# A change to a kernel

A Trainium2 kernel in Tile. Each change is traced through the code before it is run; then its result is given, and at the end why.

## The inputs

The reference program's inputs, by name, type and shape:

~~~text
x: float32 [64, 32, 256]
itok_B_1_198: int32 [64]
itok_B_0_7: int32 [64]
itok_B_0_6: int32 [64]
itok_B_0_15: int32 [64]
L0_cond_weights: float32 [200, 32, 32]
L0_attn_Wq: float32 [2048, 256]
L0_attn_Wk: float32 [2048, 256]
L0_attn_Wv: float32 [2048, 256]
L0_attn_Wg: float32 [2048, 256]
L0_attn_Wo: float32 [256, 2048]
L0_attn_Ws1: float32 [16, 256]
L0_attn_Ws2: float32 [1024, 16]
L0_attn_bs2: float32 [1024]
L0_attn_g_norm_weight: float32 [128]
L0_cond2_Wg: float32 [256, 1024]
L0_cond2_Wu: float32 [256, 1024]
L0_cond2_Wd: float32 [1024, 256]
L0_cond2_Ag: float32 [8, 256, 16]
L0_cond2_Bg: float32 [8, 16, 1024]
L0_cond2_Au: float32 [8, 256, 16]
L0_cond2_Bu: float32 [8, 16, 1024]
L0_cond2_Ad: float32 [8, 1024, 16]
L0_cond2_Bd: float32 [8, 16, 256]
L0_ffn_w1: float32 [682, 256]
L0_ffn_w3: float32 [682, 256]
L0_ffn_w2: float32 [256, 682]
L1_cond_W: float32 [256, 256]
L1_cond_A: float32 [8, 16, 256]
L1_cond_Bm: float32 [8, 256, 16]
L1_cond_scalings: float32 [8]
L1_attn_W_qkv: float32 [256, 768]
L1_attn_b_qkv: float32 [768]
L1_attn_W_dense: float32 [256, 256]
L1_attn_b_dense: float32 [256]
L1_cond2_W: float32 [16, 256, 256]
L1_cond2_b: float32 [16, 256]
L1_ffn_w_gate_up: float32 [1408, 256]
L1_ffn_w_down: float32 [256, 704]
~~~

## The kernel

This version passes the check below. Parts that the changes do not touch are left out, as marked.

~~~python
from contextlib import ExitStack
import numpy as np
import concourse.bass as bass
import concourse.tile as tile
from concourse import mybir
from concourse._compat import with_exitstack
F32 = mybir.dt.float32
I32 = mybir.dt.int32
AF = mybir.ActivationFunctionType
ALU = mybir.AluOpType
AX = mybir.AxisListType
P = 128
B = 64
T = 32
D = 256
NG = 16
ROUND = 12582912.0
_CONST = {}
_NCONST = 0
for _name, _n in (
    ("ident", 128), ("tri", 128), ("pair", 64), ("pair_scaled", 64), ("cos", 32), ("sin", 32), ("cos4", 4),
    ("sin4", 4), ("causal", 32), ("blk4", 4), ("adapter", 1), ("p_mod32", 1), ("p", 1),
# ... lines 23 to 26 left out
_IDX = {"cond_tok": (0, 16), "lora": (16, 80), "lora2": (80, 144), "expert": (144, 208), "expert_tok": (208, 224)}
def _constants():
# ... lines 29 to 31 left out
    def put(name, a):
        lo, hi = _CONST[name]
        c[:, lo:hi] = np.asarray(a, f).reshape(P, hi - lo)
    same = p[:, None] // T == p[None, :] // T
    tri = (same & (p[:, None] <= p[None, :])).astype(f)
    put("ident", np.eye(P))
    put("tri", tri)
    pair = tri[:64, :64]
    put("pair", np.concatenate([pair, pair], 0))
    put("pair_scaled", np.concatenate([pair, pair], 0) * f(128 ** -0.5))
    t = np.arange(T, dtype=f)
    inv = f(1.0) / f(10000.0) ** (np.arange(0, 128, 2, dtype=f) / f(128))
# ... lines 44 to 56 left out
    put("head2", (p[:, None] // 16 % 2 == np.arange(2)[None, :]))
    return c
@with_exitstack
def mk_kernel(
# ... lines 61 to 69 left out
):
    nc = tc.nc
    MULT, ADD, SUB, MAX, MIN = ALU.mult, ALU.add, ALU.subtract, ALU.max, ALU.min
    keep = ctx.enter_context(tc.tile_pool(name="keep", bufs=1))
    psum = ctx.enter_context(tc.tile_pool(name="psum", bufs=8, space=bass.MemoryType.PSUM))
    def bank():
        return psum.tile([P, 512], F32, tag="ps", name="ps")
    ct = keep.tile([P, _NCONST], F32, tag="ct", name="ct")
    nc.sync.dma_start(out=ct, in_=consts)
    it = keep.tile([P, 224], I32, tag="it", name="it")
    nc.sync.dma_start(out=it, in_=idxs)
    def const(name):
        lo, hi = _CONST[name]
        return ct[:, lo:hi]
    ident = const("ident")
    xq = []
    for q in range(8):
        t = keep.tile([P, 2, D], F32, tag=f"x{q}", name=f"x{q}")
# ... lines 88 to 92 left out
    scal = keep.tile([P, 1], F32, tag="scal", name="scal")
    nc.sync.dma_start(out=scal, in_=lscal)
    gnwt = keep.tile([P, 1], F32, tag="gnwt", name="gnwt")
    nc.sync.dma_start(out=gnwt, in_=gnw)
    ones = keep.tile([P, P], F32, tag="ones", name="ones")
    nc.gpsimd.memset(ones, 1.0)
    mhalf = keep.tile([P, 8], F32, tag="mhalf", name="mhalf")
    nc.gpsimd.memset(mhalf, -0.5)
    itf = keep.tile([P, 224], F32, tag="itf", name="itf")
    nc.vector.tensor_copy(itf, it)
    def idx(name, of=itf):
        lo, hi = _IDX[name]
        return of[:, lo:hi]
    cidx = keep.tile([P, NG], I32, tag="cidx", name="cidx")
    nc.vector.tensor_scalar(cidx, idx("cond_tok"), 32.0, const("p_mod32"), MULT, ADD)
    eidx = keep.tile([P, B], I32, tag="eidx", name="eidx")
    nc.vector.tensor_scalar(eidx, idx("expert"), 128.0, const("p"), MULT, ADD)
    m7 = keep.tile([P, B], F32, tag="m7", name="m7")
    nc.vector.tensor_scalar(m7, idx("lora"), const("adapter"), None, ALU.is_equal)
    m6 = keep.tile([P, B], F32, tag="m6", name="m6")
    nc.vector.tensor_scalar(m6, idx("lora2"), const("adapter"), scal, ALU.is_equal, MULT)
    slots = ctx.enter_context(tc.tile_pool(name="slots", bufs=10))
    def slot(name, shape):
        return slots.tile(shape, F32, tag="slot", name=name)
    kept = ctx.enter_context(tc.tile_pool(name="kept", bufs=1))
    f1 = kept.tile([P, 2, 768], F32, tag="f1", name="f1")
    f3 = kept.tile([P, 2, 768], F32, tag="f3", name="f3")
    f2w = kept.tile([P, 6, D], F32, tag="f2w", name="f2w")
    f13 = kept.tile([P, 2, P], F32, tag="f13", name="f13")
    guT = kept.tile([P, 2, 1408], F32, tag="guT", name="guT")
    dnT = kept.tile([P, 6, D], F32, tag="dnT", name="dnT")
    def largest(s, r, v):
        nc.vector.tensor_reduce(s, v, AX.X, MAX, apply_absolute_value=True)
        nc.vector.tensor_scalar(s, s, 1.0 / 127.0, 1e-8, MULT, MAX)
        nc.vector.reciprocal(r, s)
    def rounded(v, s, r):
        nc.vector.tensor_scalar(v, v, r, ROUND, MULT, ADD)
        nc.vector.tensor_scalar(v, v, ROUND, 127.0, SUB, MIN)
        nc.vector.tensor_scalar(v, v, -127.0, s, MAX, MULT)
    def prepare(pool):
        for t, src in ((f1, f1T), (f3, f3T), (f2w, f2T)):
            nc.scalar.dma_start(out=t, in_=src.rearrange("(c p) f -> p c f", p=P))
        nc.gpsimd.memset(dnT[:64, 5, :], 0.0)
        rows = [(wgu[k * P : (k + 1) * P, :], D) for k in range(11)]
        rows += [(wdown[k * P : (k + 1) * P, :], 704) for k in range(2)]
        tiles = {}
        def load_row(k):
            if k < len(rows):
                src, n = rows[k]
                t = pool.tile([P, n], F32, tag=f"row{n}", name=f"row{n}")
                nc.scalar.dma_start(out=t, in_=src)
                tiles[k] = t
        for t in (f1, f3, f2w):
            flat = t.rearrange("p c f -> p (c f)")
            part = pool.tile([P, 1], F32, tag="part", name="part")
            yield
            nc.vector.tensor_reduce(part, flat, AX.X, ADD, apply_absolute_value=True)
            yield
            ps = bank()
            nc.tensor.matmul(ps[:, :1], lhsT=ones, rhs=part, start=True, stop=True)
            s = pool.tile([P, 1], F32, tag="tsc", name="tsc")
            nc.vector.tensor_scalar(s, ps[:, :1], 1.0 / (682 * 256), None, MULT)
            r = pool.tile([P, 1], F32, tag="trc", name="trc")
            nc.vector.reciprocal(r, s)
            for lo in (0, 768):
                v = flat[:, lo : lo + 768]
# ... lines 159 to 163 left out
        for i, t in enumerate((f1, f3)):
            nc.gpsimd.tensor_copy(f13[:, :, i * 64 : (i + 1) * 64], t[:, :, 640:704])
        load_row(0)
        load_row(1)
        for k, (_, n) in enumerate(rows):
            t = tiles.pop(k)
            s = pool.tile([P, 1], F32, tag="qs", name="qs")
            r = pool.tile([P, 1], F32, tag="qr", name="qr")
# ... lines 172 to 175 left out
            if k < 11:
                ps = bank()
                for c in range(2):
                    nc.tensor.transpose(ps[:, c * P : (c + 1) * P], t[:, c * P : (c + 1) * P], ident)
                nc.scalar.copy(
                    guT[:, :, k * P : (k + 1) * P], ps[:, :D].rearrange("p (c f) -> p c f", c=2)
                )
            else:
                cols = slice((k - 11) * P, (k - 10) * P)
                ps, p5 = bank(), bank()
                for c in range(4):
                    nc.tensor.transpose(ps[:, c * P : (c + 1) * P], t[:, c * P : (c + 1) * P], ident)
                nc.tensor.transpose(p5[:, :P], t[:, 512:640], ident)
                nc.tensor.transpose(p5[:, P : 2 * P], t[:, 576:704], ident)
                nc.scalar.copy(dnT[:, 0:4, cols], ps.rearrange("p (c f) -> p c f", c=4))
                nc.scalar.copy(dnT[:, 4, cols], p5[:, :P])
                nc.scalar.copy(dnT[64:, 5, cols], p5[64:, P : 2 * P])
            load_row(k + 2)
    with ExitStack() as s1:
        p1 = s1.enter_context(tc.tile_pool(name="p1", bufs=1))
        work = s1.enter_context(tc.tile_pool(name="work", bufs=2))
        preparing = prepare(s1.enter_context(tc.tile_pool(name="rows", bufs=2)))
        weights = {}
        def load_weights(hq):
            got = []
            for name, src in (("wq", wqT), ("wk", wkT), ("wv", wvT), ("wg", wgT)):
                t = slot(name, [P, 2, 512])
                cols = slice(hq * 512, (hq + 1) * 512)
                if name in ("wv", "wg"):
                    nc.sync.dma_start(out=t, in_=src[:, cols].rearrange("(c p) f -> p c f", p=P))
                else:
                    for c in range(2):
                        halves = src[c * P : (c + 1) * P, cols].rearrange(
                            "p (h half r) -> p half h r", h=4, half=2
                        )
                        for half in range(2):
                            nc.sync.dma_start(
                                out=t[:, c, half * 256 : (half + 1) * 256].rearrange(
                                    "p (h r) -> p h r", h=4
                                ),
                                in_=halves[:, half, :, :],
                            )
                got.append(t)
            t = slot("wo", [P, 4, D])
            nc.sync.dma_start(
                out=t, in_=woT[hq * 512 : (hq + 1) * 512, :].rearrange("(h p) m -> p h m", p=P)
            )
            nc.vector.tensor_scalar(t, t, gnwt, None, MULT)
            weights[hq] = (*got, t)
        ws1c = p1.tile([P, 2, 16], F32, tag="ws1c", name="ws1c")
        nc.sync.dma_start(out=ws1c, in_=ws1T.rearrange("(c p) r -> p c r", p=P))
        ws1 = p1.tile([P, 2, 4, 32], F32, tag="ws1", name="ws1")
        nc.vector.memset(ws1, 0.0)
        for i in range(4):
            nc.vector.tensor_copy(ws1[:, :, i, :16], ws1c)
        ws2 = p1.tile([P, 1024], F32, tag="ws2", name="ws2")
        for i in range(4):
            nc.sync.dma_start(out=ws2[32 * i : 32 * i + 17, :], in_=ws2T)
        load_weights(0)
        load_weights(1)
        cwt = p1.tile([P, NG, T], F32, tag="cwt", name="cwt")
        for g in range(NG):
            nc.gpsimd.indirect_dma_start(
                out=cwt[:, g, :], out_offset=None, in_=condw,
                in_offset=bass.IndirectOffsetOnAxis(ap=cidx[:, g : g + 1], axis=0),
            )
        hsT = []
        for q in range(4):
            t = p1.tile([P, 2, 512], F32, tag=f"hsT{q}", name=f"hsT{q}")
            banks = [bank(), bank()]
            for gi in range(4):
                g = q * 4 + gi
                w4 = work.tile([P, 4, T], F32, tag="w4", name="w4")
                nc.vector.tensor_tensor(
                    w4,
                    cwt[:, g, :].unsqueeze(1).to_broadcast([P, 4, T]),
                    const("blk4").unsqueeze(2).to_broadcast([P, 4, T]),
                    MULT,
                )
                for c in range(2):
                    nc.tensor.matmul(
                        banks[c][:, gi * P : (gi + 1) * P],
                        lhsT=xg[g][:, c * P : (c + 1) * P],
                        rhs=w4.rearrange("p a b -> p (a b)"),
                        start=True, stop=True,
                    )
            for c in range(2):
                nc.scalar.copy(t[:, c, :], banks[c])
            hsT.append(t)
        rT = []
        for q in range(4):
            t = p1.tile([P, 512], F32, tag=f"rT{q}", name=f"rT{q}")
            ps = bank()
            for c in range(2):
# ... lines 270 to 272 left out
                )
            nc.scalar.activation(t, ps, AF.Identity, bias=const("row16"))
            rT.append(t)
        cosb = const("cos").unsqueeze(1).to_broadcast([P, 16, T])
        sinb = const("sin").unsqueeze(1).to_broadcast([P, 16, T])
        steps = [(hq, q) for hq in range(4) for q in range(8)]
        state = [{} for _ in steps]
        def at(i):
            hq, q = steps[i]
            return hq, q, weights[hq], hsT[q // 2], (q % 2) * 256, state[i]
        def project_qk(i, which, pr):
            hq, q, w, hs, lo, s = at(i)
            wt = w[0 if which == "q" else 1]
            ps = bank()
            for half in range(2):
                for c in range(2):
                    nc.tensor.matmul(
                        ps[:, half * 256 : (half + 1) * 256],
                        lhsT=wt[:, c, half * 256 + pr * P : half * 256 + (pr + 1) * P],
                        rhs=hs[:, c, lo : lo + 256], start=(c == 0), stop=(c == 1),
                    )
            a = work.tile([P, 2, 256], F32, tag="ra", name="ra")
            b = work.tile([P, 2, 256], F32, tag="rb", name="rb")
            def by_t(ap):
                return ap.rearrange("p (b t) -> p b t", t=T)
            nc.vector.tensor_tensor(by_t(a.rearrange("p h t -> p (h t)")), by_t(ps), cosb, MULT)
            nc.vector.tensor_tensor(by_t(b.rearrange("p h t -> p (h t)")), by_t(ps), sinb, MULT)
            t = work.tile([P, 2, 256], F32, tag=f"{which}T", name=f"{which}T", bufs=2)
            nc.gpsimd.tensor_tensor(t[:, 0, :], a[:, 0, :], b[:, 1, :], SUB)
            nc.gpsimd.tensor_tensor(t[:, 1, :], a[:, 1, :], b[:, 0, :], ADD)
            s[which, pr] = t
        def project_vg(i, which):
            hq, q, w, hs, lo, s = at(i)
            wt = w[2 if which == "v" else 3]
            for gi in range(2):
                ps = bank()
                for c in range(2):
                    nc.tensor.matmul(
                        ps, lhsT=hs[:, c, lo + gi * P : lo + (gi + 1) * P], rhs=wt[:, c, :],
                        start=(c == 0), stop=(c == 1),
                    )
                t = work.tile([P, 512], F32, tag=which, name=which, bufs=4)
                if which == "v":
                    nc.scalar.copy(t, ps)
                else:
                    nc.scalar.activation(t, ps, AF.Silu)
                s[which, gi] = t
        E32 = float(np.exp(np.float32(32.0)))
        def slots_exp(i):
            hq, q, w, hs, lo, s = at(i)
            r = rT[q // 2]
            es = work.tile([P, 4, 256], F32, tag="es", name="es")
            banks = [bank(), bank()]
            for major in range(2):
                for i in range(2):
                    rows = slice(32 * i, 32 * i + 17)
                    if major == 0:
                        l, m = r[rows, lo + i * P : lo + (i + 1) * P], ws2[rows, hq * 256 : (hq + 1) * 256]
                    else:
                        c0 = hq * 256 + i * P
                        l, m = ws2[rows, c0 : c0 + P], r[rows, lo : lo + 256]
                    nc.tensor.matmul(
                        banks[i][:, major * 256 : (major + 1) * 256], lhsT=l, rhs=m, start=True, stop=True
                    )
            for i in range(2):
                nc.scalar.activation(es[:, i::2, :], banks[i].rearrange("p (k m) -> p k m", k=2), AF.Exp)
            flat = es.rearrange("p k m -> p (k m)")
            nc.vector.tensor_scalar(flat, flat, E32, 1.0 / E32, MIN, MAX)
            s["es"] = es
        def cumsum(i):
            s = state[i]
            ps = bank()
            for gi in range(2):
                nc.tensor.matmul(
                    ps[:, gi * 256 : (gi + 1) * 256], lhsT=const("tri"), rhs=s["es"][:, gi, :],
                    start=True, stop=True,
                )
            t = work.tile([P, 512], F32, tag="enz", name="enz")
            nc.vector.reciprocal(t, ps)
            s["enz"] = t
        def scores(i):
            s = state[i]
            banks = [bank(), bank()]
            for gi in range(2):
                for pr in range(2):
                    k = gi * 2 + pr
                    for half in range(2):
                        for e in range(2):
                            r = slice(64 * e, 64 * e + 64)
                            for bp in range(2):
                                tok = slice(gi * P + bp * 64, gi * P + bp * 64 + 64)
                                nc.tensor.matmul(
                                    banks[e][64 * bp : 64 * bp + 64, k * 64 : (k + 1) * 64],
                                    lhsT=s["k", pr][r, half, tok], rhs=s["q", pr][r, half, tok],
                                    start=(half == 0), stop=(half == 1),
                                )
            aT = work.tile([P, 2, 4, 64], F32, tag="aT", name="aT", bufs=1)
            for e in range(2):
                nc.vector.tensor_tensor(
                    aT[:, e, :, :], banks[e][:, :256].rearrange("p (k t) -> p k t", k=4),
                    const("pair_scaled").unsqueeze(1).to_broadcast([P, 4, 64]), MULT,
                )
            s["aT"] = aT
        def halves(product):
            for h in range(4):
                for bp in range(2):
                    for gi in range(2):
                        at = bp ^ gi
                        product(gi, h, slice(64 * at, 64 * at + 64))
        def attend(i):
            s = state[i]
            banks = [bank(), bank()]
            def product(gi, h, r):
                nc.tensor.matmul(
                    banks[gi][r, h * 64 : (h + 1) * 64], lhsT=s["aT"][r, h % 2, gi * 2 + h // 2, :],
                    rhs=s["es"][r, gi, h * 64 : (h + 1) * 64], start=True, stop=True,
                )
            halves(product)
            ok = work.tile([P, 8, 64], F32, tag="ok", name="ok", bufs=1)
            for gi in range(2):
                nc.vector.tensor_tensor(
                    ok[:, gi * 4 : (gi + 1) * 4, :].rearrange("p h m -> p (h m)"), banks[gi][:, :256],
                    s["enz"][:, gi * 256 : (gi + 1) * 256], MULT,
                )
            nmx = work.tile([P, 8], F32, tag="nmx", name="nmx")
            nc.vector.tensor_reduce(nmx, ok, AX.X, MAX, negate=True)
            qv = work.tile([P, 8, 64], F32, tag="qv", name="qv", bufs=1)
            rs = work.tile([P, 8], F32, tag="rs", name="rs")
            for k in range(8):
                nc.scalar.activation(
                    qv[:, k, :], ok[:, k, :], AF.Exp, bias=nmx[:, k : k + 1],
                    accum_out=rs[:, k : k + 1],
                )
            s["qv"], s["rs"] = qv, rs
        def weigh(i):
            s = state[i]
            qe = work.tile([P, 512], F32, tag="qe", name="qe", bufs=1)
            nc.gpsimd.tensor_tensor(qe, s["qv"].rearrange("p h m -> p (h m)"), s["enz"], MULT)
            e2 = work.tile([P, 8], F32, tag="e2", name="e2")
            nc.vector.scalar_tensor_tensor(e2, s["rs"], 1e-5, s["rs"], MULT, MULT)
            s["qe"], s["e2"] = qe, e2
        def turn_qe(i):
            s = state[i]
            ps = bank()
            for k in range(4):
                nc.tensor.transpose(
                    ps[:, k * P : (k + 1) * P], s["qe"][:, k * P : (k + 1) * P], ident
                )
            t = work.tile([P, 4, P], F32, tag="qeT", name="qeT", bufs=1)
            nc.scalar.copy(t.rearrange("p k t -> p (k t)"), ps)
            s["qeT"] = t
        def mix(i):
            s = state[i]
            banks = [bank(), bank()]
            for k in range(4):
                gi, pr = k // 2, k % 2
                for odd in range(2):
                    r = slice(odd * 64, odd * 64 + 64)
                    for bp in range(2):
                        t = slice(bp * 64, bp * 64 + 64)
                        nc.tensor.matmul(
                            banks[odd][t, k * 64 : (k + 1) * 64],
                            lhsT=s["es"][r, 2 + pr, gi * P + bp * 64 : gi * P + bp * 64 + 64],
                            rhs=s["qeT"][r, k, t], start=True, stop=True,
                        )
            w2T = work.tile([P, 2, 4, 64], F32, tag="w2T", name="w2T", bufs=1)
            for odd in range(2):
                nc.vector.tensor_tensor(
                    w2T[:, odd, :, :], banks[odd][:, :256].rearrange("p (k t) -> p k t", k=4),
                    const("pair").unsqueeze(1).to_broadcast([P, 4, 64]), MULT,
                )
            s["w2T"] = w2T
        def values(i):
            s = state[i]
            f = work.tile([P, 8], F32, tag="f", name="f")
            s["f"] = f
            po = [bank(), bank()]
            def product(gi, h, r):
                nc.tensor.matmul(
                    po[gi][r, h * P : (h + 1) * P], lhsT=s["w2T"][r, h % 2, gi * 2 + h // 2, :],
                    rhs=s["v", gi][r, h * P : (h + 1) * P], start=True, stop=True,
                )
            halves(product)
            for gi in range(2):
                s["po", gi] = po[gi]
            for gi in range(2):
                for h in range(4):
                    sq = work.tile([P, P], F32, tag="sq", name="sq", bufs=1)
                    nc.scalar.activation(
                        sq, s["po", gi][:, h * P : (h + 1) * P], AF.Square,
                        accum_out=f[:, gi * 4 + h : gi * 4 + h + 1],
                    )
        def norm(i):
            s = state[i]
            nc.vector.scalar_tensor_tensor(s["f"], s["f"], 1.0 / P, s["e2"], MULT, ADD)
            f2 = work.tile([P, 8], F32, tag="f2", name="f2")
            nc.gpsimd.tensor_tensor(f2, s["f"], mhalf, ALU.pow)
            for gi in range(2):
                og = work.tile([P, 4, P], F32, tag="og", name="og")
                for h in range(4):
                    k = gi * 4 + h
                    nc.vector.scalar_tensor_tensor(
                        og[:, h, :], s["po", gi][:, h * P : (h + 1) * P], f2[:, k : k + 1],
                        s["g", gi][:, h * P : (h + 1) * P], MULT, MULT,
                    )
                s["og", gi] = og
        def turn_og(i):
            s = state[i]
            for gi in range(2):
                ps = bank()
                for h in range(4):
                    nc.tensor.transpose(ps[:, h * P : (h + 1) * P], s["og", gi][:, h, :], ident)
                t = work.tile([P, 4, P], F32, tag="ogT", name="ogT")
                nc.scalar.copy(t.rearrange("p h t -> p (h t)"), ps)
                s["ogT", gi] = t
        def leave(i):
            hq, q, w, hs, lo, s = at(i)
            ps = bank()
            for gi in range(2):
                for h in range(4):
                    nc.tensor.matmul(
                        ps[:, gi * D : (gi + 1) * D], lhsT=s["ogT", gi][:, h, :], rhs=w[4][:, h, :],
                        start=(h == 0), stop=(h == 3),
                    )
            xf = xq[q].rearrange("p g f -> p (g f)")
            nc.vector.tensor_tensor(xf, ps, xf, ADD)
            s.clear()
        def turn(n):
            def on(i, f, *a):
                if 0 <= i < len(steps):
                    f(i, *a)
            def ahead():
                if 2 <= n < len(steps):
                    next(preparing, None)
            on(n, scores)
            on(n - 1, mix)
            on(n + 1, project_qk, "q", 0)
            on(n + 1, project_qk, "k", 0)
            on(n - 1, values)
            on(n, attend)
            on(n + 1, project_qk, "q", 1)
            on(n + 1, project_qk, "k", 1)
            on(n, weigh)
            ahead()
            on(n + 1, slots_exp)
            on(n, project_vg, "v")
            on(n - 1, norm)
            on(n, project_vg, "g")
            ahead()
            on(n + 1, cumsum)
            on(n - 1, turn_og)
            on(n, turn_qe)
            on(n - 1, leave)
            ahead()
        for n in range(-1, len(steps) + 1):
            turn(n)
            if n in (8, 16):
                load_weights(n // 8 + 1)
        for _ in preparing:
            pass
    w = ctx.enter_context(tc.tile_pool(name="w", bufs=1))
    big = ctx.enter_context(tc.tile_pool(name="big", bufs=1))
    work = ctx.enter_context(tc.tile_pool(name="work2", bufs=2))
    def load(to, src):
        nc.sync.dma_start(out=to, in_=src)
        return to
    def load_w(name, shape, src):
        return load(w.tile(shape, F32, tag=name, name=name), src)
    adapters = slot("adapters", [P, 1024])
    agau = adapters[:, :512].rearrange("p (i c r) -> p i c r", i=2, c=2)
    with nc.allow_non_contiguous_dma(reason="ranks of an adapter"):
        load(agau[:, 0, :, :], ag.rearrange("(c p) r -> p c r", p=P))
        load(agau[:, 1, :, :], au.rearrange("(c p) r -> p c r", p=P))
    cgt, cut = [], []
    def load_gate_up(half):
        for to, name, src in ((cgt, "cgt", cg), (cut, "cut", cu)):
            to.append(load(
                slot(f"{name}{half}", [P, 2, 512]),
                src[:, half * 512 : (half + 1) * 512].rearrange("(c p) f -> p c f", p=P),
            ))
    load_gate_up(0)
# ... lines 554 to 556 left out
    adt = slot("adt", [P, 8, P])
    with nc.allow_non_contiguous_dma(reason="ranks of an adapter"):
        load(adt, ad.rearrange("(c p) r -> p c r", p=P))
    cdt = [
# ... lines 561 to 573 left out
    vb = w.tile([P, 2, 8, 2, 32], F32, tag="vb", name="vb")
    nc.gpsimd.memset(vb.rearrange("p g i e d -> p (g i e d)"), 0.0)
    chunks = [{} for _ in range(8)]
    def two(ap):
        return ap.rearrange("p (g f) -> p g f", g=2)
    def turned(of, name, pool, bufs=None, groups=(0, 1), to=None):
        ps = bank()
        for gi in groups:
            for c in range(2):
                nc.tensor.transpose(
                    ps[:, c * 256 + gi * P : c * 256 + (gi + 1) * P], of(gi, c), ident
                )
        t = pool.tile([P, 2, 256], F32, tag=name, name=name, bufs=bufs) if to is None else to
        cols = slice(groups[0] * P, (groups[-1] + 1) * P)
        nc.scalar.copy(t[:, :, cols], ps.rearrange("p (c t) -> p c t", c=2)[:, :, cols])
        return t
    def of_batch(m, ch):
        return m[:, ch * 8 : ch * 8 + 8].unsqueeze(2).to_broadcast([P, 8, T])
    def by_batch(ap):
        return ap.rearrange("p (b t) -> p b t", t=T)
    def tokens_in(ch):
        c = chunks[ch]
        c["xT"] = turned(lambda gi, k: xq[ch][:, gi, k * P : (k + 1) * P], "xT", big, 2)
    def adapters_in(ch):
        c = chunks[ch]
        ps = bank()
# ... lines 600 to 605 left out
        u = big.tile([P, 2, 256], F32, tag="u", name="u")
# ... lines 607 to 611 left out
        c["hT"] = big.tile([P, 8, 256], F32, tag="hT", name="hT")
    def gate_up(ch, k):
        c = chunks[ch]
        cols = slice(k * P, (k + 1) * P)
        part = slice(k % 4 * P, (k % 4 + 1) * P)
        ps = bank()
        for i, (wt, bt) in enumerate(((cgt[k // 4], bgt), (cut[k // 4], but))):
            o = ps[:, i * 256 : (i + 1) * 256]
            for j in range(2):
                nc.tensor.matmul(o, lhsT=wt[:, j, part], rhs=c["xT"][:, j, :], start=(j == 0), stop=False)
            nc.tensor.matmul(o, lhsT=bt[:, cols], rhs=c["u"][:, i, :], start=False, stop=True)
        sg = work.tile([P, 256], F32, tag="sg", name="sg")
        nc.scalar.activation(sg, ps[:, :256], AF.Silu)
        nc.vector.tensor_tensor(c["hT"][:, k, :], ps[:, 256:], sg, MULT)
    def down_adapters(ch):
        c = chunks[ch]
        ps = bank()
        for k in range(8):
            nc.tensor.matmul(
                ps[:, :256], lhsT=adt[:, k, :], rhs=c["hT"][:, k, :], start=(k == 0), stop=(k == 7)
            )
        ud = big.tile([P, 256], F32, tag="ud", name="ud")
        nc.vector.tensor_tensor(by_batch(ud), by_batch(ps[:, :256]), of_batch(m7, ch), MULT)
        c["ud"] = ud
    def down(ch):
        c = chunks[ch]
        ps = bank()
        for i in range(2):
            o = ps[:, i * 256 : (i + 1) * 256]
            for k in range(8):
# ... lines 642 to 644 left out
                )
            nc.tensor.matmul(o, lhsT=bdt[:, i * P : (i + 1) * P], rhs=c["ud"], start=False, stop=True)
        yT = big.tile([P, 2, 256], F32, tag="yT", name="yT")
        nc.scalar.copy(yT.rearrange("p c t -> p (c t)"), ps)
        c["yT"] = yT
        c["gT"] = big.tile([P, 8, 256], F32, tag="hT", name="gT")
    def ffn_up(ch, k):
        c = chunks[ch]
        yT, gT = c["yT"], c["gT"]
        ps = bank()
        sg = work.tile([P, 256], F32, tag="sg", name="sg")
        if k < 5:
            for i, wt in enumerate((f1, f3)):
                for j in range(2):
# ... lines 659 to 661 left out
                    )
            nc.scalar.activation(sg, ps[:, :256], AF.Silu)
            nc.vector.tensor_tensor(gT[:, k, :], ps[:, 256:], sg, MULT)
        else:
            for j in range(2):
                nc.tensor.matmul(
                    ps[:, :256], lhsT=f13[:, j, :], rhs=yT[:, j, :], start=(j == 0), stop=(j == 1)
                )
            nc.scalar.activation(sg[:64, :], ps[:64, :256], AF.Silu)
            nc.vector.tensor_tensor(gT[:64, 5, :], ps[64:, :256], sg[:64, :], MULT)
    def ffn_down(ch):
        c = chunks[ch]
        ps = bank()
        for gi in range(2):
            for k in range(6):
                n = P if k < 5 else 64
                nc.tensor.matmul(
                    ps[:, gi * D : (gi + 1) * D], lhsT=c["gT"][:n, k, gi * P : (gi + 1) * P],
                    rhs=f2w[:n, k, :], start=(k == 0), stop=(k == 5),
                )
        x = xq[ch].rearrange("p g f -> p (g f)")
        nc.vector.tensor_tensor(x, ps, x, ADD)
    def linear_in(ch):
        c = chunks[ch]
        c["xT"] = turned(lambda gi, k: xq[ch][:, gi, k * P : (k + 1) * P], "xT", big, 2)
        nc.gpsimd.tensor_tensor(xq[ch], xq[ch], db.unsqueeze(1).to_broadcast([P, 2, D]), ADD)
    def linear_adapters(ch):
        c = chunks[ch]
        ps = bank()
        for k in range(2):
            nc.tensor.matmul(
                ps[:, :256], lhsT=la[:, k, :], rhs=c["xT"][:, k, :], start=(k == 0), stop=(k == 1)
            )
        xa = big.tile([P, 256], F32, tag="xa", name="xa")
        nc.vector.tensor_tensor(by_batch(xa), by_batch(ps[:, :256]), of_batch(m6, ch), MULT)
        c["xa"] = xa
    def linear(ch):
        c = chunks[ch]
        ps = bank()
        for i in range(2):
            o = ps[:, i * 256 : (i + 1) * 256]
            for k in range(2):
                nc.tensor.matmul(
                    o, lhsT=lw[:, k, i * P : (i + 1) * P], rhs=c["xT"][:, k, :], start=(k == 0), stop=False
                )
            nc.tensor.matmul(o, lhsT=lbt[:, i * P : (i + 1) * P], rhs=c["xa"], start=False, stop=True)
        eT = big.tile([P, 2, 256], F32, tag="eT", name="eT", bufs=2)
        nc.scalar.copy(eT.rearrange("p c t -> p (c t)"), ps)
        c["eT"] = eT
    def qkv(ch):
        c = chunks[ch]
        qk = work.tile([P, 2, 2, 16, 16], F32, tag="qk", name="qk", bufs=1)
        for gi in range(2):
            for o in range(2):
                ps = bank()
                for k in range(2):
# ... lines 718 to 720 left out
                    )
                def part(ap, lo, n):
                    return ap.rearrange("p (h s d) -> p s h d", s=3, d=16)[:, lo : lo + n, :, :]
                bias = qkvb[:, o * 384 : (o + 1) * 384]
                nc.vector.tensor_tensor(
                    qk[:, gi, :, o * 8 : (o + 1) * 8, :], part(ps[:, :384], 0, 2), part(bias, 0, 2), ADD
                )
                for e in range(2):
                    def of_head(ap):
                        return part(ap, 2, 1)[:, 0, :, :].rearrange("p (i e) d -> p i e d", e=2)[:, :, e, :]
                    nc.vector.tensor_tensor(
                        vb[:, gi, o * 4 : (o + 1) * 4, e, e * 16 : (e + 1) * 16],
                        of_head(ps[:, :384]), of_head(bias), ADD,
                    )
        ra = work.tile([P, 64, 4], F32, tag="ra4", name="ra4", bufs=1)
        rb = work.tile([P, 64, 4], F32, tag="rb4", name="rb4", bufs=1)
        v = qk.rearrange("p g s h d -> p (g s h) d")
        def freq(name, lo, n):
            return const(name)[:, lo : lo + n].unsqueeze(1).to_broadcast([P, 64, n])
        nc.vector.tensor_tensor(ra, v[:, :, 0:4], freq("cos4", 0, 4), MULT)
        nc.vector.tensor_tensor(rb[:, :, 0:2], v[:, :, 2:4], freq("sin4", 0, 2), MULT)
# ... lines 742 to 744 left out
    def turn_qk(ch):
# ... lines 746 to 748 left out
        for which, ps in ((0, pq), (1, pk)):
# ... lines 750 to 755 left out
        qT = work.tile([P, 4, P], F32, tag="qT2", name="qT2", bufs=1)
        nc.scalar.mul(qT.rearrange("p k t -> p (k t)"), pq, 0.25)
        kb = work.tile([P, 16, 2, T], F32, tag="kb", name="kb", bufs=1)
        nc.vector.tensor_tensor(
            kb, by_batch(pk).unsqueeze(2).to_broadcast([P, 16, 2, T]),
            const("head2").unsqueeze(1).unsqueeze(3).to_broadcast([P, 16, 2, T]), MULT,
        )
        c["qT"], c["kb"] = qT, kb
    def attn_scores(ch, k):
# ... lines 765 to 767 left out
        banks = c["banks"]
# ... lines 769 to 779 left out
        s = work.tile([P, 2, 16, T], F32, tag="sc", name="sc", bufs=1)
# ... lines 781 to 787 left out
        mx = work.tile([P, 32], F32, tag="mx2", name="mx2")
# ... lines 789 to 791 left out
    def attn_exp(ch):
        c = chunks[ch]
        flat = c["s"].rearrange("p h j -> p (h j)")
        nc.scalar.activation(flat, flat, AF.Exp)
    def attn_weights(ch):
        c = chunks[ch]
        rs = work.tile([P, 32], F32, tag="rs2", name="rs2")
        nc.vector.tensor_reduce(rs, c["s"], AX.X, ADD)
        nc.vector.reciprocal(rs, rs)
        nc.vector.tensor_tensor(c["s"], c["s"], rs.unsqueeze(2).to_broadcast([P, 32, T]), MULT)
        pT = work.tile([P, 32, T], F32, tag="pT", name="pT", bufs=1)
        nc.vector.transpose(pT.rearrange("p h t -> p (h t)"), c["s"].rearrange("p h j -> p (h j)"))
        c["pT"] = pT
    def attn_values(ch, k):
# ... lines 806 to 808 left out
        banks = c["banks"]
        gi, o = k // 2, k % 2
# ... lines 811 to 821 left out
        aoT = work.tile([P, 4, 4, T], F32, tag="aoT", name="aoT", bufs=1)
# ... lines 823 to 825 left out
    def attn_out(ch):
        c = chunks[ch]
        ps = bank()
        for gi in range(2):
            for o in range(2):
                nc.tensor.matmul(
                    ps[:, gi * D : (gi + 1) * D],
                    lhsT=c["aoT"][:, gi * 2 + o, :, :].rearrange("p b t -> p (b t)"), rhs=dw[:, o, :],
                    start=(o == 0), stop=(o == 1),
                )
        x = xq[ch].rearrange("p g f -> p (g f)")
        nc.vector.tensor_tensor(x, ps, x, ADD)
    experts = {}
    def fetch(ch, b):
        got = experts.setdefault(ch, {})
        if b < 8:
            at, table = eidx[:, ch * 8 + b : ch * 8 + b + 1], ew
            t = work.tile([P, 2, D], F32, tag="we", name="we", bufs=8)
            to = t.rearrange("p c f -> p (c f)")
            got[b] = t
        else:
            at, table = idx("expert_tok", it)[:, ch * 2 + b - 8 : ch * 2 + b - 7], eb
            if b == 8:
                got[8] = work.tile([P, 2, D], F32, tag="eb", name="eb", bufs=1)
            to = got[8][:, b - 8, :]
        row = work.tile([P, 1], I32, tag="at", name="at", bufs=10)
# ... lines 852 to 855 left out
    def experts_in(ch):
        c = chunks[ch]
        c["x3T"] = turned(
            lambda gi, k: xq[ch][:, gi, :].rearrange("p (i two) -> p two i", two=2)[:, k, :], "x3T", work, 1
        )
    def run_experts(ch, groups=(0, 1)):
        c = chunks[ch]
        got = experts[ch]
        bias = got[8]
        ps = bank()
        for gi in groups:
# ... lines 867 to 873 left out
        if groups[0] == 0:
            c["y"] = work.tile([P, 2, D], F32, tag="y", name="y", bufs=1)
            c["y3T"] = work.tile([P, 2, 256], F32, tag="y3T", name="y3T", bufs=1)
# ... lines 877 to 880 left out
        s = work.tile([P, 2], F32, tag="ys", name="ys")
        r = work.tile([P, 2], F32, tag="yr", name="yr")
        largest(s[:, :n], r[:, :n], y[:, g, :] if n > 1 else y[:, groups[0], :])
        for i, gi in enumerate(groups):
            rounded(y[:, gi, :], s[:, i : i + 1], r[:, i : i + 1])
    def turn_y(ch, groups=(0, 1)):
        c = chunks[ch]
        turned(lambda gi, k: c["y"][:, gi, k * P : (k + 1) * P], "", None, None, groups, c["y3T"])
    def quant_up(ch, gi):
        c = chunks[ch]
        h = work.tile([P, 704], F32, tag="h", name="h")
        for n in range(2):
# ... lines 893 to 901 left out
            sg = work.tile([P, 352], F32, tag="sg2", name="sg2")
# ... lines 903 to 905 left out
    def quant_h(ch, gi):
        h = chunks[ch]["h", gi]
        s = work.tile([P, 1], F32, tag="hs", name="hs")
        r = work.tile([P, 1], F32, tag="hr", name="hr")
        largest(s, r, h)
        rounded(h, s, r)
    def turn_h(ch, gi):
        c = chunks[ch]
        if gi == 0:
            c["h3T"] = work.tile([P, 2, 6, P], F32, tag="h3T", name="h3T", bufs=1)
        h, h3T = c["h", gi], c["h3T"]
        ps, last = bank(), bank()
        for k in range(4):
            nc.tensor.transpose(ps[:, k * P : (k + 1) * P], h[:, k * P : (k + 1) * P], ident)
        for k, lo in ((0, 512), (1, 576)):
            nc.tensor.transpose(last[:, k * P : (k + 1) * P], h[:, lo : lo + P], ident)
        nc.scalar.copy(h3T[:, gi, 0:4, :], ps.rearrange("p (k t) -> p k t", k=4))
        nc.scalar.copy(h3T[:, gi, 4:6, :], last[:, :256].rearrange("p (k t) -> p k t", k=2))
    def quant_down(ch, gi):
        c = chunks[ch]
        apart = ch == 7
        if gi == 0:
            c["res"] = work.tile([P, 2, D], F32, tag="res", name="res", bufs=1)
        if gi == 0 or apart:
            c["last"] = bank()
        ps, res = c["last"], c["res"]
# ... lines 932 to 945 left out
        def on(i, f, *a):
            if 0 <= i < 8:
                f(i, *a)
# ... lines 949 to 1056 left out
        for gi in range(2):
# ... lines 1058 to 1064 left out
def kernel(**inputs):
# ... lines 1066 to 1068 left out
    def per_token(i):
        return np.repeat(i.reshape(NG, 4).T, T, axis=0)
    def to_all(i):
        return np.broadcast_to(i[None, :], (P, i.shape[0]))
# ... lines 1073 to 1079 left out
    def ranks(m):
        return m.transpose(1, 0, 2).reshape(m.shape[1], -1)
    def padded(m, axis):
        pad = [(0, 0), (0, 0)]
        pad[axis] = (0, 768 - m.shape[axis])
        return np.pad(m, pad)
# ... lines 1086 to 1125 left out
    for name, v in arrays.items():
        v = np.ascontiguousarray(v)
        sent[f"in_{name}"] = v
        args.append(
            nc.dram_tensor(f"in_{name}", v.shape, mybir.dt.from_np(v.dtype), kind="ExternalInput").ap()
        )
    args.append(nc.dram_tensor("out_0", (B * T, D), F32, kind="ExternalOutput").ap())
# ... lines 1133 to 1137 left out
~~~

## The check

Each version is built for the chip and then run in the instruction-level simulator with its race detector on. The run must end, and the outputs must be finite and agree with the reference within bounds. A version can fail by a data race, a semaphore race, a deadlock, NaN or inf, wrong values, a read of memory that it has not written, or a refusal by the build. The simulator fills memory that was never written with NaN and refuses most reads of bytes that still belong to an earlier tile. Tile gives a tile its slot at its first write; tiles of one tag take their slots in the order in which the code first writes them, while other ready work may be reordered; a deadlock over slots is found when the kernel is built.

## Change 1, to the kernel above

~~~diff
--- before.py
+++ after.py
@@ -220,8 +220,10 @@
             nc.sync.dma_start(
                 out=t, in_=woT[hq * 512 : (hq + 1) * 512, :].rearrange("(h p) m -> p h m", p=P)
             )
+            weights[hq] = (*got, t)
+        def scale_wo(hq):
+            t = weights[hq][4]
             nc.vector.tensor_scalar(t, t, gnwt, None, MULT)
-            weights[hq] = (*got, t)
         ws1c = p1.tile([P, 2, 16], F32, tag="ws1c", name="ws1c")
         nc.sync.dma_start(out=ws1c, in_=ws1T.rearrange("(c p) r -> p c r", p=P))
         ws1 = p1.tile([P, 2, 4, 32], F32, tag="ws1", name="ws1")
@@ -301,6 +303,8 @@
             nc.gpsimd.tensor_tensor(t[:, 0, :], a[:, 0, :], b[:, 1, :], SUB)
             nc.gpsimd.tensor_tensor(t[:, 1, :], a[:, 1, :], b[:, 0, :], ADD)
             s[which, pr] = t
+        def by_parity(ap):
+            return ap.rearrange("p (r e d) -> p r e d", r=2, e=2)
         def project_vg(i, which):
             hq, q, w, hs, lo, s = at(i)
             wt = w[2 if which == "v" else 3]
@@ -315,7 +319,11 @@
                 if which == "v":
                     nc.scalar.copy(t, ps)
                 else:
-                    nc.scalar.activation(t, ps, AF.Silu)
+                    to, of = by_parity(t), by_parity(ps)
+                    nc.scalar.activation(to[:, :, 0, :], of[:, :, 0, :], AF.Silu)
+                    for half in range(2):
+                        here, there = slice(half * 64, half * 64 + 64), slice(64 - half * 64, P - half * 64)
+                        nc.scalar.activation(to[here, :, 1, :], of[there, :, 1, :], AF.Silu)
                 s[which, gi] = t
         E32 = float(np.exp(np.float32(32.0)))
         def slots_exp(i):
@@ -339,16 +347,25 @@
             flat = es.rearrange("p k m -> p (k m)")
             nc.vector.tensor_scalar(flat, flat, E32, 1.0 / E32, MIN, MAX)
             s["es"] = es
+        def quarters(product):
+            for e in range(2):
+                for at in range(2):
+                    out = at ^ e
+                    product(e, slice(64 * at, 64 * at + 64), slice(64 * out, 64 * out + 64))
         def cumsum(i):
             s = state[i]
-            ps = bank()
+            banks = [bank(), bank()]
             for gi in range(2):
-                nc.tensor.matmul(
-                    ps[:, gi * 256 : (gi + 1) * 256], lhsT=const("tri"), rhs=s["es"][:, gi, :],
-                    start=True, stop=True,
-                )
-            t = work.tile([P, 512], F32, tag="enz", name="enz")
-            nc.vector.reciprocal(t, ps)
+                def product(e, rows, out):
+                    nc.tensor.matmul(
+                        banks[e][out, gi * P : (gi + 1) * P].rearrange("p (r m) -> p r m", r=2),
+                        lhsT=const("pair")[rows, :],
+                        rhs=by_parity(s["es"][:, gi, :])[rows, :, e, :], start=True, stop=True,
+                    )
+                quarters(product)
+            t = work.tile([P, 2, 256], F32, tag="enz", name="enz")
+            for e in range(2):
+                nc.vector.reciprocal(t[:, e, :], banks[e][:, :256])
             s["enz"] = t
         def scores(i):
             s = state[i]
@@ -373,26 +390,23 @@
                     const("pair_scaled").unsqueeze(1).to_broadcast([P, 4, 64]), MULT,
                 )
             s["aT"] = aT
-        def halves(product):
-            for h in range(4):
-                for bp in range(2):
-                    for gi in range(2):
-                        at = bp ^ gi
-                        product(gi, h, slice(64 * at, 64 * at + 64))
         def attend(i):
             s = state[i]
             banks = [bank(), bank()]
-            def product(gi, h, r):
-                nc.tensor.matmul(
-                    banks[gi][r, h * 64 : (h + 1) * 64], lhsT=s["aT"][r, h % 2, gi * 2 + h // 2, :],
-                    rhs=s["es"][r, gi, h * 64 : (h + 1) * 64], start=True, stop=True,
-                )
-            halves(product)
+            for k in range(4):
+                gi, pr = k // 2, k % 2
+                def product(e, rows, out):
+                    h = pr * 2 + e
+                    nc.tensor.matmul(
+                        banks[e][out, k * 64 : (k + 1) * 64], lhsT=s["aT"][rows, e, k, :],
+                        rhs=s["es"][rows, gi, h * 64 : (h + 1) * 64], start=True, stop=True,
+                    )
+                quarters(product)
             ok = work.tile([P, 8, 64], F32, tag="ok", name="ok", bufs=1)
-            for gi in range(2):
+            for e in range(2):
                 nc.vector.tensor_tensor(
-                    ok[:, gi * 4 : (gi + 1) * 4, :].rearrange("p h m -> p (h m)"), banks[gi][:, :256],
-                    s["enz"][:, gi * 256 : (gi + 1) * 256], MULT,
+                    ok[:, e * 4 : (e + 1) * 4, :].rearrange("p k m -> p (k m)"), banks[e][:, :256],
+                    s["enz"][:, e, :], MULT,
                 )
             nmx = work.tile([P, 8], F32, tag="nmx", name="nmx")
             nc.vector.tensor_reduce(nmx, ok, AX.X, MAX, negate=True)
@@ -407,7 +421,11 @@
         def weigh(i):
             s = state[i]
             qe = work.tile([P, 512], F32, tag="qe", name="qe", bufs=1)
-            nc.gpsimd.tensor_tensor(qe, s["qv"].rearrange("p h m -> p (h m)"), s["enz"], MULT)
+            nc.gpsimd.tensor_tensor(
+                qe.rearrange("p (k e m) -> p e k m", k=4, e=2),
+                s["qv"].rearrange("p (e k) m -> p e k m", e=2),
+                s["enz"].rearrange("p e (k m) -> p e k m", k=4), MULT,
+            )
             e2 = work.tile([P, 8], F32, tag="e2", name="e2")
             nc.vector.scalar_tensor_tensor(e2, s["rs"], 1e-5, s["rs"], MULT, MULT)
             s["qe"], s["e2"] = qe, e2
@@ -433,7 +451,8 @@
                         nc.tensor.matmul(
                             banks[odd][t, k * 64 : (k + 1) * 64],
                             lhsT=s["es"][r, 2 + pr, gi * P + bp * 64 : gi * P + bp * 64 + 64],
-                            rhs=s["qeT"][r, k, t], start=True, stop=True,
+                            rhs=s["qeT"][r, k, (bp ^ odd) * 64 : (bp ^ odd) * 64 + 64],
+                            start=True, stop=True,
                         )
             w2T = work.tile([P, 2, 4, 64], F32, tag="w2T", name="w2T", bufs=1)
             for odd in range(2):
@@ -447,20 +466,22 @@
             f = work.tile([P, 8], F32, tag="f", name="f")
             s["f"] = f
             po = [bank(), bank()]
-            def product(gi, h, r):
-                nc.tensor.matmul(
-                    po[gi][r, h * P : (h + 1) * P], lhsT=s["w2T"][r, h % 2, gi * 2 + h // 2, :],
-                    rhs=s["v", gi][r, h * P : (h + 1) * P], start=True, stop=True,
-                )
-            halves(product)
-            for gi in range(2):
-                s["po", gi] = po[gi]
-            for gi in range(2):
-                for h in range(4):
+            s["po"] = po
+            for k in range(4):
+                gi, pr = k // 2, k % 2
+                def product(e, rows, out):
+                    h = pr * 2 + e
+                    nc.tensor.matmul(
+                        po[e][out, k * P : (k + 1) * P], lhsT=s["w2T"][rows, e, k, :],
+                        rhs=s["v", gi][rows, h * P : (h + 1) * P], start=True, stop=True,
+                    )
+                quarters(product)
+            for e in range(2):
+                for k in range(4):
                     sq = work.tile([P, P], F32, tag="sq", name="sq", bufs=1)
                     nc.scalar.activation(
-                        sq, s["po", gi][:, h * P : (h + 1) * P], AF.Square,
-                        accum_out=f[:, gi * 4 + h : gi * 4 + h + 1],
+                        sq, po[e][:, k * P : (k + 1) * P], AF.Square,
+                        accum_out=f[:, e * 4 + k : e * 4 + k + 1],
                     )
         def norm(i):
             s = state[i]
@@ -468,14 +489,14 @@
             f2 = work.tile([P, 8], F32, tag="f2", name="f2")
             nc.gpsimd.tensor_tensor(f2, s["f"], mhalf, ALU.pow)
             for gi in range(2):
-                og = work.tile([P, 4, P], F32, tag="og", name="og")
-                for h in range(4):
-                    k = gi * 4 + h
+                s["og", gi] = work.tile([P, 4, P], F32, tag="og", name="og")
+            for e in range(2):
+                for k in range(4):
+                    gi, h = k // 2, k % 2 * 2 + e
                     nc.vector.scalar_tensor_tensor(
-                        og[:, h, :], s["po", gi][:, h * P : (h + 1) * P], f2[:, k : k + 1],
-                        s["g", gi][:, h * P : (h + 1) * P], MULT, MULT,
-                    )
-                s["og", gi] = og
+                        s["og", gi][:, h, :], s["po"][e][:, k * P : (k + 1) * P],
+                        f2[:, e * 4 + k : e * 4 + k + 1], s["g", gi][:, h * P : (h + 1) * P], MULT, MULT,
+                    )
         def turn_og(i):
             s = state[i]
             for gi in range(2):
@@ -483,7 +504,12 @@
                 for h in range(4):
                     nc.tensor.transpose(ps[:, h * P : (h + 1) * P], s["og", gi][:, h, :], ident)
                 t = work.tile([P, 4, P], F32, tag="ogT", name="ogT")
-                nc.scalar.copy(t.rearrange("p h t -> p (h t)"), ps)
+                to = t.rearrange("p (r e) t -> p r e t", e=2)
+                of = ps.rearrange("p (r e t) -> p r e t", r=2, e=2)
+                nc.scalar.copy(to[:, :, 0, :], of[:, :, 0, :])
+                for half in range(2):
+                    here, there = slice(half * 64, half * 64 + 64), slice(64 - half * 64, P - half * 64)
+                    nc.scalar.copy(to[:, :, 1, here], of[:, :, 1, there])
                 s["ogT", gi] = t
         def leave(i):
             hq, q, w, hs, lo, s = at(i)
@@ -506,28 +532,31 @@
                     next(preparing, None)
             on(n, scores)
             on(n - 1, mix)
+            on(n + 1, slots_exp)
             on(n + 1, project_qk, "q", 0)
             on(n + 1, project_qk, "k", 0)
             on(n - 1, values)
             on(n, attend)
+            on(n + 1, cumsum)
             on(n + 1, project_qk, "q", 1)
             on(n + 1, project_qk, "k", 1)
             on(n, weigh)
             ahead()
-            on(n + 1, slots_exp)
             on(n, project_vg, "v")
             on(n - 1, norm)
             on(n, project_vg, "g")
             ahead()
-            on(n + 1, cumsum)
             on(n - 1, turn_og)
             on(n, turn_qe)
             on(n - 1, leave)
             ahead()
-        for n in range(-1, len(steps) + 1):
-            turn(n)
-            if n in (8, 16):
-                load_weights(n // 8 + 1)
+        with tc.manual_schedule():
+            for n in range(-1, len(steps) + 1):
+                turn(n)
+                if n in (8, 16):
+                    load_weights(n // 8 + 1)
+                if n % 8 == 0 and n < 32:
+                    scale_wo(n // 8)
         for _ in preparing:
             pass
     w = ctx.enter_context(tc.tile_pool(name="w", bufs=1))
~~~

### Trace

1. Hunks, in order.
- `load_weights`: the `gnwt` multiply of `wo` moves to `scale_wo(hq)` (tag `slot`, 10 bufs).
- `by_parity`: a view `(r e d)`.
- `project_vg` "g": one Silu becomes three; odd heads swap partition halves.
- `quarters`; `cumsum` takes two banks, `pair` and 64-row tiles; `enz` becomes [P,2,256].
- `halves` removed; `attend` banks by parity `e`; `ok` is indexed `e*4+k`.
- `weigh`: three-dimensional views of `qe`, `qv`, `enz` on GpSimd.
- `mix`: rhs columns `(bp ^ odd)*64`.
- `values`, `norm`: `po[e]`, `f` and `f2` at `e*4+k`.
- `turn_og`: one copy becomes three.
- `turn`: `slots_exp` and `cumsum` move earlier; the loop sits under `tc.manual_schedule()`, with `scale_wo` calls.

2. Is `wo` scaled once, before it is read? `n % 8 == 0 and n < 32` holds for n = 0, 8, 16, 24; in Python -1 % 8 = 7, and 32 is excluded. `leave(0)` runs in turn 1, `leave(8)` in turn 9, `leave(16)` in 17, `leave(24)` in 25, each after its scale. `weights[2]` is loaded after turn 8 and `weights[3]` after turn 16, before `scale_wo(2)` and `scale_wo(3)`. Each `wo` gets one multiply, in time.

3. `quarters` by hand: (e0, rows 0:64, out 0:64), (e0, 64:128, 64:128), (e1, 0:64, 64:128), (e1, 64:128, 0:64). Even heads keep token order. Odd heads come out with halves swapped. Both halves of both banks are written.

4. `cumsum`. `es[:, gi, :]` is 256 wide, so d = 64 and head h = 2r+e. The output column is gi*128 + r*64 = k*64 with k = 2gi+r. `put("pair", np.concatenate([pair, pair], 0))` puts `tri[:64,:64]` on both halves. `tri` is block-diagonal at T = 32, so its lower 64×64 block is the same matrix. Columns 0:256 are written over gi = 0, 1, and `banks[e][:, :256]` reads exactly those. Every matmul has `start=True, stop=True`, so nothing accumulates.

5. `attend`. `aT[rows, e, k, :]` equals the old `[r, h % 2, gi*2 + h//2]` for h = 2pr+e. For k=3, e=1: gi=1, h=3, `es` columns 192:256, bank 1 columns 192:256. `enz[:, 1, 192:256]` holds gi=1, r=1, e=1, also swapped. Layouts match, and `nmx`, `rs`, `qv`, `e2` all inherit index `e*4+k`.

6. `weigh` to `mix`. `qe` viewed as `(k e m)` puts (k, e) at column k*128 + e*64, which is the old gi*256 + h*64. The transpose of block k gives rows (e, m) and token columns, swapped for rows 64:128. In `mix` with odd=1, bp=0, the lhsT takes tokens gi*128+0:64 and the rhs takes columns 64:128, where those tokens now sit. With odd=0 the columns are unchanged. `w2T` is therefore in natural order, as `pair` masking needs. The GpSimd operands are all SBUF, cover 2×4×64 elements and start at partition 0.

7. `values`, `norm`, gate. `po[e][out, k*P:(k+1)*P]` fills 512 columns, swapped for e=1. `f[:, e*4+k]` meets `e2` at the same index and swap. In the gate, d = 128; half=0 writes `to[0:64,:,1,:]` from `of[64:128]`, half=1 the reverse, and the first activation covers e=0. All 512 columns of `g` are written. For e=1, k=2: gi=1, h=1, `f2[:, 6]`, `g` columns 128:256, a swapped head. (gi, h) takes all eight values, so both `og` tiles are complete.

8. `turn_og`. After the transpose, tokens are columns of `ps`; `to[:, :, 1, here]` from `of[:, :, 1, there]` undoes the swap along the free axis. `leave` reads `ogT` in natural order.

9. Is the shifted activation legal? Input and output each have 64 partitions, starting at 0 or 64, each reached through dim 0 of its own pattern, PSUM to SBUF on ScalarE. On differing start partitions for ScalarE the Trainium skill does not say; this stays a small refusal risk. All three readers of that bank are on one engine.

10. Does `quarters` collide in PSUM? The first two products are adjacent, come from row tiles 0 and 64, and write bank 0. The old `at = bp ^ gi` order alternated banks between neighbours. The Trainium skill, "PSUM — Partial Sum Buffer", warns, quoting AWS, that different row tiles may not use one bank at once and that software must keep them apart. Its measured failure is for one bank × quadrant, and it reports different quadrants of a bank as clean for pairs of engines. Here `out = at ^ e` fixes the mapping: bank 0 partitions 0:64 only from rows 0:64, 64:128 only from rows 64:128; bank 1 the reverse. No bank × quadrant sees two row tiles within a tile's life, for k = 0 to 3. At quadrant granularity this closes; at whole-bank granularity it does not, so a conflict report remains possible.

11. Slots in written order, middle turn n.
- `es` (2): es(n+1) is written after `mix(n-1)`, the last reader of es(n-1); es(n) holds the other slot.
- `enz` (2): enz(n+1) comes before `weigh(n)`, but enz(n-1) was freed by `weigh(n-1)` a turn earlier.
- `qT`, `kT` (2 each): both tiles of step n are last read in `scores(n)`, first in the turn.
- `og` (2): both of step n-2 were freed in the previous `turn_og`.
- `slot` (10): the reload after turn 8 follows `leave(7)`, the last reader of set 0; likewise turn 16 and `leave(15)`.
- `ok`, `qv`, `qe`, `aT`, `w2T`, `qeT` (1 each) keep writer-after-reader order.
No first write needs a slot whose last reader is written later.

12. PSUM, 8 banks. `po` holds 2 from `values(n-1)` to `norm(n-1)`. Between them: `attend` 2, `cumsum` 2, projections 1+1, `ahead`, v 2. Each is read out in the function that fills it, so in written order 2 + 2 banks suffice. Tile allocates from a free pool, so `po` blocks nobody. Turn -1 runs `slots_exp(0)`, the projections and `cumsum(0)` in a valid order; turn 32 runs only step 31's tail.

13. The yields of `prepare` at lines 159–163 and 172–175 are left out. The printed part takes and drains its banks together and calls `load_row(k + 2)` after row k's transposes. What `manual_schedule` does beyond its name the Trainium skill does not say; steps 11 and 12 show the written order is itself runnable. SBUF sizes are unchanged: `enz` stays 2048 bytes.

14. Weighing. Values agree through every swap, coverage is complete, and no slot cycle appears. No fault is certain. The riskiest new access is the adjacent pair of row-tile matmuls into one bank in `quarters`, closed at quadrant granularity by `out = at ^ e`. Behind it rank a refusal of the shifted activation and a slot deadlock under the manual order. The version is expected to pass.

Verdict before the run: it passes the check (chance of passing: 69 in 100).

### Result

The version passed the check.

## Why change 1 passed

A near version failed with a data race:

~~~text
PsumBankConflict: PSUM bank conflict (core 0): PE WRITE(ps_355) and the earlier PE WRITE(ps_355) both use PSUM bank 7, partitions 0-31, and nothing orders them: the earlier instruction is PE instruction #56 and engine PE is only synchronized with PE instructions through #44. PSUM collision: two Tensor Engine matmuls from different row tiles (stationary operands at SBUF partitions 64 and 0, tiling mode 64x64) write the same PSUM bank quadrant (partitions 0-63 and 0-63) without ordering. The PE array runs different row tiles of one tiling mode concurrently; on trn2 this is NRT error 1004 (PSUM_COLLISION) at 4 or more fp32 columns per matmul and silently wrong sums at 1-2 columns.
[cut]
~~~

From that version to this one (the hunks that bear on the fault; 2 others are left out):

~~~diff
--- before.py
+++ after.py
@@ -349,21 +349,22 @@
             s["es"] = es
         def quarters(product):
-            for flip in range(2):
-                for e in range(2):
-                    for at in range(2):
-                        out = at ^ e
-                        product(at ^ flip, e, slice(64 * at, 64 * at + 64), slice(64 * out, 64 * out + 64))
+            for e in range(2):
+                for at in range(2):
+                    out = at ^ e
+                    product(e, slice(64 * at, 64 * at + 64), slice(64 * out, 64 * out + 64))
         def cumsum(i):
             s = state[i]
             banks = [bank(), bank()]
-            def product(gi, e, rows, out):
-                nc.tensor.matmul(
-                    by_parity(banks[gi][:, :256])[out, :, e, :], lhsT=const("pair")[rows, :],
-                    rhs=by_parity(s["es"][:, gi, :])[rows, :, e, :], start=True, stop=True,
-                )
-            quarters(product)
-            t = work.tile([P, 512], F32, tag="enz", name="enz")
             for gi in range(2):
-                nc.vector.reciprocal(t[:, gi * 256 : (gi + 1) * 256], banks[gi][:, :256])
+                def product(e, rows, out):
+                    nc.tensor.matmul(
+                        banks[e][out, gi * P : (gi + 1) * P].rearrange("p (r m) -> p r m", r=2),
+                        lhsT=const("pair")[rows, :],
+                        rhs=by_parity(s["es"][:, gi, :])[rows, :, e, :], start=True, stop=True,
+                    )
+                quarters(product)
+            t = work.tile([P, 2, 256], F32, tag="enz", name="enz")
+            for e in range(2):
+                nc.vector.reciprocal(t[:, e, :], banks[e][:, :256])
             s["enz"] = t
         def scores(i):
@@ -393,17 +394,18 @@
             s = state[i]
             banks = [bank(), bank()]
-            for pr in range(2):
-                def product(gi, e, rows, out):
+            for k in range(4):
+                gi, pr = k // 2, k % 2
+                def product(e, rows, out):
                     h = pr * 2 + e
                     nc.tensor.matmul(
-                        banks[gi][out, h * 64 : (h + 1) * 64], lhsT=s["aT"][rows, e, gi * 2 + pr, :],
+                        banks[e][out, k * 64 : (k + 1) * 64], lhsT=s["aT"][rows, e, k, :],
                         rhs=s["es"][rows, gi, h * 64 : (h + 1) * 64], start=True, stop=True,
                     )
                 quarters(product)
             ok = work.tile([P, 8, 64], F32, tag="ok", name="ok", bufs=1)
-            for gi in range(2):
+            for e in range(2):
                 nc.vector.tensor_tensor(
-                    ok[:, gi * 4 : (gi + 1) * 4, :].rearrange("p h m -> p (h m)"), banks[gi][:, :256],
-                    s["enz"][:, gi * 256 : (gi + 1) * 256], MULT,
+                    ok[:, e * 4 : (e + 1) * 4, :].rearrange("p k m -> p (k m)"), banks[e][:, :256],
+                    s["enz"][:, e, :], MULT,
                 )
             nmx = work.tile([P, 8], F32, tag="nmx", name="nmx")
@@ -461,20 +467,20 @@
             s["f"] = f
             po = [bank(), bank()]
-            for pr in range(2):
-                def product(gi, e, rows, out):
+            s["po"] = po
+            for k in range(4):
+                gi, pr = k // 2, k % 2
+                def product(e, rows, out):
                     h = pr * 2 + e
                     nc.tensor.matmul(
-                        po[gi][out, h * P : (h + 1) * P], lhsT=s["w2T"][rows, e, gi * 2 + pr, :],
+                        po[e][out, k * P : (k + 1) * P], lhsT=s["w2T"][rows, e, k, :],
                         rhs=s["v", gi][rows, h * P : (h + 1) * P], start=True, stop=True,
                     )
                 quarters(product)
-            for gi in range(2):
-                s["po", gi] = po[gi]
-            for gi in range(2):
-                for h in range(4):
+            for e in range(2):
+                for k in range(4):
                     sq = work.tile([P, P], F32, tag="sq", name="sq", bufs=1)
                     nc.scalar.activation(
-                        sq, s["po", gi][:, h * P : (h + 1) * P], AF.Square,
-                        accum_out=f[:, gi * 4 + h : gi * 4 + h + 1],
+                        sq, po[e][:, k * P : (k + 1) * P], AF.Square,
+                        accum_out=f[:, e * 4 + k : e * 4 + k + 1],
                     )
         def norm(i):
~~~

The place that could most easily break is `quarters`, which issues 64×64 matmuls from row tiles 0 and 64 back to back. The rule stands in the message and in the Trainium skill, "PSUM — Partial Sum Buffer": unordered TensorE writes from different row tiles of one tiling mode into one bank × quadrant collide, even at different columns.

Here the bank is `banks[e]` or `po[e]` and the partitions are `out = at ^ e`. With `e` fixed per bank, each half of a bank is written by one row tile only.

The near version chose the bank by `gi = at ^ flip`, so both parities shared a bank. Its fourth product (flip 0, e 1, at 1) writes `banks[1]`, partitions 0:64, from rows 64:128. Its fifth (flip 1, e 0, at 0) writes the same partitions from rows 0:64. That fits "SBUF partitions 64 and 0" and "partitions 0-63 and 0-63". The pair is likely in `cumsum`, the first caller: 32 + 8 + 4 + 8 = 52 matmuls precede it, making its fourth #56. `attend` and `values` had the same mapping. The original `halves` was safe because rows and output shared `r`.

The skill also quotes AWS forbidding two row tiles in one bank at once, whatever the quadrant, wider than the message. This version shares banks across quadrants; on a chip that is not run.

The trace in hindsight. Step 10 decided it: `out = at ^ e` with the bank chosen by `e` gives each bank × quadrant one row tile, the property the near version lacked.

The result settles three doubts for the check: the conflict test works per quadrant (step 10), the build accepts the partition-shifted Silu (step 9), and no slot deadlock arises under `tc.manual_schedule()` (steps 11 to 13). The whole-bank doubt stays open for the chip.

Steps 12 and 13 rested partly on the left-out yields of `prepare`. Step 13 had no rule for `manual_schedule`, and step 9 none for differing start partitions.

To carry over. When a change reorders 64-row matmuls or moves their output partitions, list bank, output partitions and stationary start partition for every matmul into a PSUM tile, and check that no bank × quadrant is written from two row tiles without ordering. Alternating banks between neighbours or using disjoint columns does not replace that list.
